# A change to a kernel

A Trainium2 kernel in Tile. Each change is traced through the code before it is run; then its result is given, and at the end why.

## The inputs

The reference program's inputs, by name, type and shape:

~~~text
x: float32 [6250, 160]
src: int32 [100000]
dst: int32 [100000]
edge_attr_10: float32 [100000, 10]
edge_attr_12: float32 [100000, 12]
edge_attr_3: float32 [100000, 3]
edge_attr_4: float32 [100000, 4]
edge_attr_64: float32 [100000, 64]
edge_attr_8: float32 [100000, 8]
node_vec1: float32 [6250, 1]
node_vec1_n2: float32 [6250, 1]
node_vec1_n3: float32 [6250, 1]
L0_gnn_W_sc0: float32 [64, 64]
L0_gnn_W_sc1: float32 [32, 32]
L0_gnn_W_l1_0: float32 [64, 64]
L0_gnn_W_l1_1: float32 [32, 32]
L0_gnn_W_fc1: float32 [12, 100]
L0_gnn_W_fc2: float32 [100, 192]
L0_gnn_W_l2_0: float32 [96, 64]
L0_gnn_W_l2_1: float32 [96, 32]
L1_gnn_Ws_sc_a: float32 [64, 64]
L1_gnn_Wv_sc_a: float32 [32, 32]
L1_gnn_Ws_sc_c: float32 [64, 64]
L1_gnn_Wv_sc_c: float32 [32, 32]
L1_gnn_Ws_l1_a: float32 [64, 64]
L1_gnn_Wv_l1_a: float32 [32, 32]
L1_gnn_Ws_l1_c: float32 [64, 64]
L1_gnn_Wv_l1_c: float32 [32, 32]
L1_gnn_W_fc1: float32 [10, 100]
L1_gnn_W_fc2: float32 [100, 192]
L1_gnn_Ws_l2_a: float32 [96, 96]
L1_gnn_Wv_l2_a: float32 [96, 96]
L1_gnn_Ws_l2_c: float32 [96, 96]
L1_gnn_Wv_l2_c: float32 [96, 96]
L1_gnn_Ws_l3: float32 [96, 64]
L1_gnn_Wv_l3: float32 [96, 32]
L2_gnn_W_skip0: float32 [64, 96]
L2_gnn_W_skip1: float32 [32, 32]
L2_gnn_W_nl0: float32 [64, 64]
L2_gnn_W_nl1: float32 [32, 32]
L2_gnn_W_fc1: float32 [64, 64]
L2_gnn_W_fc2: float32 [64, 224]
L2_gnn_W_out_s: float32 [96, 96]
L2_gnn_W_out_v: float32 [128, 32]
L3_gnn_sc_w0: float32 [64, 64]
L3_gnn_sc_w1: float32 [32, 32]
L3_gnn_lin1_w0: float32 [64, 64]
L3_gnn_lin1_w1: float32 [32, 32]
L3_gnn_fc_w1: float32 [8, 64]
L3_gnn_fc_w2: float32 [64, 192]
L3_gnn_lin2_w0: float32 [96, 64]
L3_gnn_lin2_w1: float32 [96, 32]
L3_gnn_lin3_w: float32 [96, 1]
~~~

## The kernel

This version passes the check below. Parts that the changes do not touch are left out, as marked.

~~~python
import math
from contextlib import ExitStack
import numpy as np
import concourse.bass as bass
import concourse.tile as tile
from concourse import mybir
from concourse._compat import with_exitstack
from concourse.bass import ds
F32 = mybir.dt.float32
BF16 = mybir.dt.bfloat16
I32 = mybir.dt.int32
AF = mybir.ActivationFunctionType
# ... lines 13 to 18 left out
P = 128
NT = (N + P - 1) // P
NB = 7
JM = E // P
JR = E - JM * P
JC = JM + 1
SC = 11
NCHUNK = JM // SC
T = 832
CH = 8
G = 4
# ... lines 30 to 35 left out
C_X = math.cos(math.pi / 8)
I3 = 1.0 / math.sqrt(3.0)
LAYERS = (
# ... lines 39 to 43 left out
BN = 120
BK = (N + BN - 1) // BN
LASTN = N - (BK - 1) * BN
S = 16
LASTS = 2
EP = E + S * P
EVERY, LO, UP = slice(None), slice(0, 64), slice(64, 96)
@with_exitstack
def general(ctx: ExitStack, tc: tile.TileContext, a: dict, out: bass.AP, x_raw):
    nc = tc.nc
    const = ctx.enter_context(tc.tile_pool(name="g_const", bufs=1))
    dram = ctx.enter_context(tc.tile_pool(name="g_dram", bufs=1, space=DRAM))
# ... lines 56 to 58 left out
    skip = {li: dram.tile([NT // NB, P, NB, w], F32, name=f"g_skip{li}") for li, w in ((2, 192), (3, 160))}
# ... lines 60 to 75 left out
        st = stat.tile([P, 6], F32, name="bst")
# ... lines 77 to 108 left out
    for b in range(NT // NB):
        t0, t1 = b * NB, min((b + 1) * NB, NT - 1)
# ... lines 111 to 116 left out
    before = srt.tile([P, P], F32, name="before")
    nc.vector.tensor_scalar(before, jp, 0.0, None, op0=ALU.is_gt)
# ... lines 119 to 125 left out
    def sort(key, row, loc, base, tag):
# ... lines 127 to 155 left out
        past = srt.tile([NT - 1, T], F32, name="past")
        nc.vector.tensor_scalar(past, tile_no[: NT - 1, :], ends_c[: NT - 1, :], None, op0=ALU.is_ge)
        pb = srt_ps.tile([1, 2, 512], F32, name="ps_base")
        for s in range(2):
            nc.tensor.matmul(pb[:, s, : T // 2], lhsT=ones[: NT - 1, 0:1],
                             rhs=past[:, s * T // 2 : (s + 1) * T // 2], start=True, stop=True)
        width = 96 + 3 * (LAYERS[0]["mv"] if tag == "dst" else LAYERS[2]["mv"])
        nc.vector.tensor_scalar(base.rearrange("p (s t) -> p s t", s=2), pb[:, :, : T // 2],
# ... lines 164 to 174 left out
        slot = hi
        nc.vector.tensor_copy(slot, pos)
        nc.vector.tensor_scalar(row, slot, 10, 10, op0=ALU.arith_shift_right,
                                op1=ALU.logical_shift_left)
        part = srt.tile([P, JC], I32, name="part")
        nc.vector.tensor_scalar(part, slot, P - 1, 3, op0=ALU.bitwise_and,
                                op1=ALU.logical_shift_left)
        nc.vector.tensor_tensor(row, row, part, ALU.bitwise_or)
        nc.vector.tensor_scalar(part, slot, 7, CH - 1, op0=ALU.arith_shift_right,
                                op1=ALU.bitwise_and)
        nc.vector.tensor_tensor(row, row, part, ALU.bitwise_or)
    def scatter(rec, rec_in, width, row, idx, loc, i_idx, i_loc, tag, extra=None):
        for c in range(NCHUNK + 1):
            j0, n, rows = (c * SC, SC, P) if c < NCHUNK else (JM, 1, JR)
# ... lines 189 to 192 left out
            else:
                nc.sync.dma_start(st[:rows, 0:1, :], rec_in[JM * P : E, :].rearrange(
                    "(p j) c -> p j c", j=1))
            nc.scalar.copy(st[:rows, :n, i_idx].bitcast(I32), idx[:rows, j0 : j0 + n])
            nc.scalar.copy(st[:rows, :n, i_loc], loc[:rows, j0 : j0 + n])
            if extra is not None:
                extra(st, rows, j0, n)
            for j in range(n):
                d = nc.gpsimd.indirect_dma_start(
                    out=rec, out_offset=bass.IndirectOffsetOnAxis(
                        ap=row[:rows, j0 + j : j0 + j + 1], axis=0),
                    in_=st[:rows, j, :], in_offset=None)
                tc.declare_no_dep(d.ins, group=tag, reason="each edge has a row of its own")
                tc.add_to_no_dep_group(tag, d.ins)
                yield
    with tc.tile_pool(name="g_srt1", bufs=1) as srt1:
# ... lines 209 to 211 left out
        for _ in scatter(rec1, a["rec1"], R1, row1, key_src, loc1, IDX1, LOC1, "rec1"):
            pass
# ... lines 214 to 222 left out
    nc.vector.tensor_mul(rhat, rhat, rn[:, :, None].to_broadcast([P, JC, 3]))
    sort_stack.close()
    def unit_vectors(st, rows, j0, n):
        nc.scalar.copy(st[:rows, :n, 0:3], rhat[:rows, j0 : j0 + n, :])
        nc.scalar.copy(st[:rows, :n, 3:5], rhat[:rows, j0 : j0 + n, 0:2])
    rec2_writes = scatter(rec2, a["rec2"], R2, row2, key_dst, loc2, IDX2, LOC2, "rec2", unit_vectors)
    wp = ctx.enter_context(tc.tile_pool(name="g_weights", bufs=1))
    every, lo, up = slice(None), slice(0, 64), slice(64, 96)
    def weight(li, name, *scales):
        w = a[f"L{li}_{name}"]
        t = wp.tile(list(w.shape), F32, name=f"g_w_{name}")
# ... lines 234 to 237 left out
    def weights_in(li):
        if li == 0:
            return (weight(0, "as", (every, slice(0, 64), 1 / 8), (every, slice(64, 128), C_S / 8)),
                    weight(0, "av", (every, slice(0, 96), 32 ** -0.5),
                           (every, slice(96, 192), C_S * 32 ** -0.5)))
        if li == 1:
            return (weight(1, "as", (every, slice(128, 256), C_S)),
                    weight(1, "av", (every, slice(192, 384), C_S)))
# ... lines 246 to 250 left out
        if li in (0, 3):
# ... lines 252 to 254 left out
    def weights_out(li):
        if li == 0:
            f = C_X * 96 ** -0.5 * 8 ** -0.5
            return (weight(0, "os", (lo, every, f), (up, every, f * I3)),
                    weight(0, "ov", (every, every, f)))
        if li == 1:
            return (weight(1, "os", (every, every, C_X)), weight(1, "ov", (every, every, C_X)),
                    weight(1, "ms", (lo, every, 1 / 4), (up, every, I3 / 4)),
                    weight(1, "mv", (every, every, 1 / 4)))
        if li == 2:
            return (weight(2, "os", (every, every, 1 / 32)),
                    weight(2, "ov", (lo, every, 3 ** 0.5 / 32), (up, every, 1 / 32),
                           (slice(96, 128), every, 1.5 ** 0.5 / 32)))
        f, g = 96 ** -0.5 / 4, 0.1 * 96 ** -0.5 / 4
        angle = slice(64, 65)
        return (weight(3, "os", (lo, lo, f), (up, lo, f * I3), (lo, angle, g), (up, angle, g * I3)),
                weight(3, "ov", (every, every, f)))
# ... lines 272 to 275 left out
    def nodes_in(li, b, w, wk, pp):
        TW = LAYERS[li]["tw"]
        as_, av_ = w
        bt = slice(b * NB, (b + 1) * NB)
# ... lines 280 to 283 left out
        tb = wk.tile([P, NB, TW], F32, name="tb")
        SW = {2: 192, 3: 160}.get(li)
        sk = wk.tile([P, NB, SW], F32, name="sk") if SW else None
        for i in range(NB):
# ... lines 288 to 303 left out
            if li == 1:
# ... lines 305 to 308 left out
                nc.scalar.activation(tb[:, i, :], pa[:, 0, :160], AF.Copy, scale=attr(0, t))
# ... lines 310 to 316 left out
            mix(pa, 0, 64, 0, TW - 64, 0)
            sw = as_.shape[1] - 64
            mix(pa, TW, sw, 64, 96, TW - 64)
            own = pa[:, TW : TW + sw + 96]
            if li == 2:
                nc.scalar.copy(tb[:, i, :], pa[:, :TW])
                nc.vector.tensor_copy(sk[:, i, :], own)
                continue
            nc.scalar.activation(tb[:, i, :], pa[:, :TW], AF.Copy, scale=attr(0, t))
            if li == 0:
                nc.vector.scalar_tensor_tensor(xt, own, attr(0, t), xt, op0=ALU.mult, op1=ALU.add)
            else:
                nc.vector.tensor_scalar(sk[:, i, :], own, attr(0, t), None, op0=ALU.mult)
        nc.sync.dma_start(batch(table[li], b), tb)
        if sk is not None:
            nc.sync.dma_start(skip[li][b], sk)
    def edges(li, acc, filler):
        cfg = LAYERS[li]
        K, H, W, per, MV, TW = (cfg[k] for k in ("k", "h", "w", "per", "mv", "tw"))
        AW = 96 + 3 * MV
# ... lines 337 to 339 left out
        es = ExitStack()
        lp = es.enter_context(tc.tile_pool(name=f"g_ld{li}", bufs=3))
        wk = es.enter_context(tc.tile_pool(name=f"g_edge{li}", bufs=2))
        p_t = es.enter_context(tc.tile_pool(name=f"g_p_t{li}", bufs=1, space=PSUM))
        p_w = es.enter_context(tc.tile_pool(name=f"g_p_w{li}", bufs=2, space=PSUM))
        def part_a(c, half, rt, fc):
            g0 = half * G
            ge = lp.tile([P, G, TW], F32, name="ge")
            for g in range(G):
                nc.gpsimd.indirect_dma_start(
                    out=ge[:, g, :], out_offset=None, in_=table[li],
                    in_offset=bass.IndirectOffsetOnAxis(
                        ap=rt[:, g0 + g, i_idx : i_idx + 1].bitcast(I32), axis=0))
# ... lines 353 to 357 left out
            nc.scalar.copy(ft, pf)
# ... lines 359 to 365 left out
            pw = p_w.tile([P, G, 256], F32, name="pw")
            for g in range(G):
                nc.tensor.matmul(pw[:, g, :W], lhsT=hh[:, g, :], rhs=w2, start=True, stop=True)
            return c, g0, rt, ge, pw
        def part_b(c, g0, rt, ge, pw):
            gs = slice(g0, g0 + G)
            oh = wk.tile([P, G, P], F32, name="oh")
            nc.vector.tensor_tensor(oh, iota1[:, None, :].to_broadcast([P, G, P]),
                                    rt[:, gs, i_loc : i_loc + 1].to_broadcast([P, G, P]),
                                    ALU.is_equal)
            msg = wk.tile([P, G, AW], F32, name="msg")
            mvec = msg[:, :, 96:].rearrange("p g (c m) -> p g c m", c=3)
            e0 = ge[:, :, 0:64]
            e1 = ge[:, :, 64:160].rearrange("p g (c u) -> p g c u", c=3)
            y0 = None if li == 2 else rt[:, gs, 0:1]
            yv = rt[:, gs, 0:3] if li == 2 else rt[:, gs, 1:4]
            yv32 = yv[:, :, :, None].to_broadcast([P, G, 3, 32])
            tt = nc.vector.tensor_tensor
            t1 = wk.tile([P, G, 2, 64], F32, name="t1")
            if li == 2:
                tt(msg[:, :, 0:64], pw[:, :, 0:64], e0, ALU.mult)
                tt(t1[:, :, 1, :], pw[:, :, 64:128], e0, ALU.mult)
            else:
                tt(t1, pw[:, :, 0:128].rearrange("p g (k u) -> p g k u", k=2),
                   e0[:, :, None, :].to_broadcast([P, G, 2, 64]), ALU.mult)
                tt(msg[:, :, 0:64], t1[:, :, 0, :], y0.to_broadcast([P, G, 64]), ALU.mult)
            tt(mvec[:, :, :, 0:64], t1[:, :, 1:2, :].to_broadcast([P, G, 3, 64]),
               yv[:, :, :, None].to_broadcast([P, G, 3, 64]), ALU.mult)
            pr = wk.tile([P, G, 3, 32], F32, name="pr")
            tt(pr, e1, yv32, ALU.mult)
            dot = wk.tile([P, G, 32], F32, name="dot")
            nc.vector.tensor_reduce(dot, pr.rearrange("p g c u -> p g u c"), AX.X, ALU.add)
            tt(msg[:, :, 64:96], pw[:, :, 160:192], dot, ALU.mult)
            if li == 2:
                tt(mvec[:, :, :, 64:96], e1, pw[:, :, None, 128:160].to_broadcast([P, G, 3, 32]),
                   ALU.mult)
                e5 = ge[:, :, 64:224].rearrange("p g (c u) -> p g c u", c=5)
                y5 = rt[:, gs, 0:5]
                cr = wk.tile([P, G, 3, 32], F32, name="cr")
                tt(cr, e5[:, :, 1:4, :], y5[:, :, 2:5, None].to_broadcast([P, G, 3, 32]), ALU.mult)
                tt(pr, e5[:, :, 2:5, :], y5[:, :, 1:4, None].to_broadcast([P, G, 3, 32]), ALU.mult)
                tt(cr, cr, pr, ALU.subtract)
                tt(mvec[:, :, :, 96:128], cr, pw[:, :, None, 192:224].to_broadcast([P, G, 3, 32]),
                   ALU.mult)
            else:
                wy = wk.tile([P, G, 32], F32, name="wy")
                tt(wy, pw[:, :, 128:160], y0.to_broadcast([P, G, 32]), ALU.mult)
                tt(mvec[:, :, :, 64:96], e1, wy[:, :, None, :].to_broadcast([P, G, 3, 32]), ALU.mult)
            t0 = c * CH + g0
            _, at = nc.values_load_multi_w_load_instructions(
                base[0:1, t0 : t0 + G], engines=[mybir.EngineType.DVE], min_val=0,
                max_val=(NT - 1) * AW,
                skip_runtime_bounds_check_because="a count of at most NT - 1 bucket ends, times AW")
            for g in range(G):
                pg = p_t.tile([P, AW], F32, name="pg", bufs=2)
                nc.tensor.matmul(pg, lhsT=oh[:, g, :], rhs=msg[:, g, :], start=True, stop=True)
                s = acc[:, ds(at[g], AW)]
                nc.vector.tensor_add(s, s, pg)
        pending = None
        for c in range(T // CH):
            rt = lp.tile([P, CH, width], F32, name="rt")
            nc.sync.dma_start(rt, rec[c * CH * P : (c + 1) * CH * P, :].rearrange(
                "(p g) c -> p g c", g=CH))
            fc = wk.tile([P, CH * K], F32, name="fc")
            nc.scalar.copy(fc.rearrange("p (g k) -> p g k", g=CH),
                           rt[:, :, cfg["fe"] : cfg["fe"] + K])
            for half in range(CH // G):
                got = part_a(c, half, rt, fc)
                if pending is not None:
                    part_b(*pending)
                pending = got
                filler()
        part_b(*pending)
        es.close()
# ... lines 440 to 443 left out
    def nodes_out(li, b, acc, w, wk, pp):
        MV = LAYERS[li]["mv"]
        AW = 96 + 3 * MV
        sk = None
        if li >= 2:
            sk = wk.tile([P, NB, 192 if li == 2 else 160], F32, name="sk_out")
            nc.sync.dma_start(sk, skip[li][b])
# ... lines 451 to 453 left out
        for i in range(NB):
            t = b * NB + i
            nk, deep = (2, 1) if li == 1 else (1, 2)
# ... lines 457 to 462 left out
            pt = pp.tile([MV, 4, nk, P], F32, name="pt_out", bufs=deep)
            for k in range(4):
                rows = 96 if k == 0 else MV
                o = t * AW + (0 if k == 0 else 96 + (k - 1) * MV)
                if li == 1:
                    nc.tensor.matmul(pt[:, k], lhsT=acc[:, o : o + rows], rhs=dg, start=True, stop=True)
                else:
                    nc.tensor.transpose(pt[:rows, k, 0, :], acc[:, o : o + rows], ident)
            at = wk.tile([MV, 4, nk, P], F32, name="at")
            if MV > 96:
                nc.scalar.copy(at[:96, 0:1], pt[:96, 0:1])
                nc.scalar.copy(at[:, 1:4], pt[:, 1:4])
            else:
                nc.scalar.copy(at, pt)
# ... lines 477 to 503 left out
            if li == 2:
                os_ = wk.tile([P, 192], F32, name="os_")
                nc.vector.tensor_add(os_, po[:, :192], sk[:, i, :])
# ... lines 507 to 510 left out
                nc.vector.tensor_mul(vec3(gv[:, 64:]), natural(os_[:, 96:]),
                                     sg[:, 64:96, None].to_broadcast([P, 32, 3]))
# ... lines 513 to 523 left out
        mid = float(np.float32(two_pi - hi))
# ... lines 525 to 535 left out
        pi = float(np.nextafter(np.float32(math.pi), np.float32(0)))
# ... lines 537 to 540 left out
        for k, part in enumerate((sk, conv)):
            nc.vector.tensor_mul(part, part, cs[:, k].to_broadcast([P, NB, 160]))
# ... lines 543 to 549 left out
    def no_filler():
        pass
    def rec2_filler():
        for _ in range(2):
            next(rec2_writes, None)
    acc, acc_width, acc_stack = None, 0, ExitStack()
    for li in range(5):
        with tc.tile_pool(name=f"g_nodes{li}", bufs=2) as wk, \
                tc.tile_pool(name=f"g_nodes_ps{li}", bufs=2, space=PSUM) as pp:
            w_out = weights_out(li - 1) if li > 0 else None
            w_in = weights_in(li) if li < 4 else None
            for b in range(NT // NB):
                if li > 0:
                    nodes_out(li - 1, b, acc, w_out, wk, pp)
# ... lines 564 to 568 left out
        if width != acc_width:
# ... lines 570 to 572 left out
            pool = acc_stack.enter_context(tc.tile_pool(name=f"g_acc{li}", bufs=1, side="right"))
            acc, acc_width = pool.tile([P, width], F32, name="acc"), width
        cut = width // 2 if li > 0 else width
        nc.vector.memset(acc[:, :cut], 0.0)
        if cut < width:
            nc.gpsimd.memset(acc[:, cut:], 0.0)
        edges(li, acc, rec2_filler if li < 2 else no_filler)
        if li == 1:
            for _ in rec2_writes:
                pass
    acc_stack.close()
@with_exitstack
def gnn_kernel(ctx: ExitStack, tc: tile.TileContext, a: dict, out: bass.AP):
    nc = tc.nc
    shared = ctx.enter_context(tc.tile_pool(name="shared", bufs=1))
    dram = ctx.enter_context(tc.tile_pool(name="dram", bufs=1, space=DRAM))
# ... lines 589 to 591 left out
    with tc.If(irregular != 0) as arms:
        general(tc, a, out, x_raw)
    with arms.Else():
        f.layers()
class Fast:
# ... lines 597 to 603 stand in the diff
        self.skip = {li: dram.tile([BK, BN, w], F32, name=f"skip{li}") for li, w in ((2, 192), (3, 160))}
    def prologue(self):
        nc, tc, a, sh = self.nc, self.tc, self.a, self.shared
        jp = sh.tile([P, P], I32, name="jp")
        nc.gpsimd.iota(jp, pattern=[[1, P]], base=0, channel_multiplier=-1)
        self.ident = sh.tile([P, P], F32, name="ident")
        nc.vector.tensor_scalar(self.ident, jp, 0.0, None, op0=ALU.is_equal)
        self.before = sh.tile([P, P], F32, name="before")
        nc.vector.tensor_scalar(self.before, jp, 0.0, None, op0=ALU.is_gt)
# ... lines 613 to 625 left out
        es = ExitStack()
        pro = es.enter_context(tc.tile_pool(name="pro", bufs=1))
        pro_ps = es.enter_context(tc.tile_pool(name="pro_ps", bufs=1, space=PSUM))
# ... lines 629 to 640 left out
        step = 9
        for b in range(0, BK - 1, step):
            b1 = min(b + step, BK - 1)
# ... lines 644 to 656 left out
        for i, name in enumerate(("dst", "src")):
# ... lines 658 to 660 left out
            for b in range(BK):
                hit = pro.tile([P, JC], BF16, name="hit", bufs=4)
                nc.vector.tensor_scalar(hit, ids[name], float(b), None, op0=ALU.is_equal)
                if name == "src":
                    junk = pro.tile([P, JC], BF16, name="junk", bufs=2)
                    nc.scalar.activation(junk, hit, AF.Copy, accum_out=count[:, b : b + 1])
# ... lines 667 to 697 left out
        nc.vector.scalar_tensor_tensor(self.off, ends, -1.0, po[:, 0, :], op0=ALU.add, op1=ALU.add)
        with tc.tile_pool(name="nodes0", bufs=2) as wk, \
                tc.tile_pool(name="nodes0_ps", bufs=4, space=PSUM) as pp:
            w = self.weights_in(0, wk)
            live = []
# ... lines 703 to 709 stand in the diff
    def weight(self, pool, li, name, *scales):
        w = self.a[f"L{li}_{name}"]
        t = pool.tile(list(w.shape), F32, name=f"w{li}_{name}")
        self.nc.sync.dma_start(t, w)
        for r, c, f in scales:
            self.nc.vector.tensor_scalar(t[r, c], t[r, c], f, None, op0=ALU.mult)
        return t
    def weights_in(self, li, p):
        w, q = self.weight, 32 ** -0.5
        if li == 0:
            return (w(p, 0, "as", (EVERY, slice(0, 64), 1 / 8), (EVERY, slice(64, 128), C_S / 8)),
                    w(p, 0, "av", (EVERY, slice(0, 96), q), (EVERY, slice(96, 192), C_S * q)))
        if li == 1:
            return (w(p, 1, "as", (EVERY, slice(128, 256), C_S)),
                    w(p, 1, "av", (EVERY, slice(192, 384), C_S)))
        if li == 2:
            return w(p, 2, "as"), w(p, 2, "av")
        return w(p, 3, "as", (EVERY, EVERY, 1 / 8)), w(p, 3, "av", (EVERY, EVERY, q))
    def weights_edge(self, li, p):
# ... lines 729 to 731 left out
        both = ((EVERY, EVERY, k ** -0.5),), ((EVERY, EVERY, h ** -0.5),)
        s1, s2 = both if li in (0, 3) else ((), ())
        w1, w2 = self.a[f"L{li}_w1r"], self.weight(p, li, "w2y", *s2)
        t = p.tile([P, h], F32, name=f"w{li}_w1r")
        for r in range(4):
            self.nc.sync.dma_start(t[32 * r : 32 * r + k, :], w1)
        for r in range(4):
            for rows, c, f in s1:
                q = slice(32 * r, 32 * r + k)
                self.nc.vector.tensor_scalar(t[q, c], t[q, c], f, None, op0=ALU.mult)
# ... lines 742 to 750 stand in the diff
                first, last = w(p, 1, f"m{n}t"), w(p, 1, f"o{n}")
                ps = pp.tile([96, 2 * width], F32, name="ps_w", tag="node")
                for k in range(2):
# ... lines 754 to 771 stand in the diff
        ve.tensor_scalar(s.bitcast(I32), v.bitcast(I32), 1, None, op0=ALU.arith_shift_right)
        ve.tensor_scalar(y.bitcast(I32), s.bitcast(I32), -1.0, float(0x5F3759DF), op0=ALU.mult, op1=ALU.add)
        ve.tensor_scalar(h, v, -0.5, None, op0=ALU.mult)
        one = y.shape[-1] == 1
        for _ in range(3):
# ... lines 777 to 784 left out
    def nodes_in(self, li, b, w, wk, pp):
        nc = self.nc
        TW = LAYERS[li]["tw"]
        as_, av_ = w
        xt = self.x[:BN, b, :]
        st = wk.tile([BN, 6], F32, name="bst")
# ... lines 791 to 803 stand in the diff
        if nk == 2:
# ... lines 805 to 823 stand in the diff
                                 (TW, sw, 64 * nk, 0, as_), (TW + sw, 96, (TW - 64) * nk, 1, av_)):
            rows = 64 if row == 0 else 96
# ... lines 826 to 832 stand in the diff
        if li in (0, 3):
            nc.scalar.activation(tb, pa[:, :TW], AF.Copy, scale=z)
# ... lines 835 to 852 stand in the diff
        xt = self.x[:BN, b, :]
        if li >= 2:
            sk = wk.tile([BN, 192 if li == 2 else 160], F32, name="sk_out")
# ... lines 856 to 887 stand in the diff
        if li < 2:
            if li == 1:
                am = wk.tile([BN, 2], F32, name="am")
                nc.vector.tensor_scalar(am, self.nvec[:BN, 0:2, b], self.attr(2, b), None, op0=ALU.mult)
            pv = po[:, v0 : v0 + 3 * nv].rearrange("p (c k w) -> p k w c", c=3, k=nk)
            for k in range(nk):
# ... lines 894 to 900 stand in the diff
            os_ = wk.tile([BN, 192], F32, name="os_")
# ... lines 902 to 914 stand in the diff
        nc.vector.tensor_scalar(ang, po[:, 160:161], z, None, op0=ALU.mult)
        nc.vector.tensor_scalar(conv[:, :64], po[:, :64], z, None, op0=ALU.mult)
        nc.vector.tensor_scalar(vec(conv[:, 64:]), natural(po[:, 64:160]), z, None, op0=ALU.mult)
        two_pi, hi = 2 * math.pi, 6.28125
        mid = float(np.float32(two_pi - hi))
        turns = wk.tile([BN, 1], F32, name="turns")
        nc.vector.tensor_scalar(turns, ang, 1 / two_pi, None, op0=ALU.mult)
        nc.vector.tensor_scalar(turns, turns, 12582912.0, None, op0=ALU.add)
        nc.vector.tensor_scalar(turns, turns, 12582912.0, None, op0=ALU.subtract)
        for part in (hi, mid, two_pi - hi - mid):
            nc.vector.scalar_tensor_tensor(ang, turns, -part, ang, op0=ALU.mult, op1=ALU.add)
        red = wk.tile([BN, 2], F32, name="red")
        nc.vector.tensor_scalar(red[:, 0:1], ang, math.pi / 2, None, op0=ALU.add)
        nc.vector.tensor_scalar(turns, red[:, 0:1], math.pi, -two_pi, op0=ALU.is_gt, op1=ALU.mult)
        nc.vector.tensor_add(red[:, 0:1], red[:, 0:1], turns)
        nc.vector.tensor_copy(red[:, 1:2], ang)
        pi = float(np.nextafter(np.float32(math.pi), np.float32(0)))
# ... lines 932 to 943 stand in the diff
        nc.vector.memset(pos, 0.0)
        for b in range(BK):
            hit = wk.tile([P, JC], BF16, name="hit2", bufs=2)
            nc.vector.tensor_scalar(hit, self.src_b, float(b), None, op0=ALU.is_equal)
# ... lines 948 to 950 left out
            yield
            nc.vector.tensor_mul(cum, cum, hit)
            nc.vector.tensor_add(pos, pos, cum)
            yield
        nc.vector.tensor_copy(row, pos)
        yield
    def scatter(self, wk, row, key_dst, src_f, rhat):
# ... lines 958 to 960 left out
        def stage(c):
            j0, n, rows = chunks[c]
            st = wk.tile([P, SC, R2], F32, name="st", bufs=4)
            if rows == P:
                nc.sync.dma_start(st, a["rec2"][0 : JM * P, :].rearrange(
                    "(p j) c -> p j c", j=JM)[:, j0 : j0 + n, :])
            else:
                nc.sync.dma_start(st[:rows, 0:1, :], a["rec2"][JM * P : E, :].rearrange(
                    "(p j) c -> p j c", j=1))
            staged.append(st)
        for c, (j0, n, rows) in enumerate(chunks):
            while len(staged) < min(c + 3, len(chunks)):
                stage(len(staged))
            st, js = staged[c], slice(j0, j0 + n)
            nc.scalar.copy(st[:rows, :n, IDX2].bitcast(I32), key_dst[:rows, js])
            nc.scalar.copy(st[:rows, :n, LOC2], src_f[:rows, js])
            nc.scalar.copy(st[:rows, :n, 0:3], rhat[:rows, js, :])
            nc.scalar.copy(st[:rows, :n, 3:5], rhat[:rows, js, 0:2])
            yield
            for j in range(n):
                d = nc.gpsimd.indirect_dma_start(
                    out=self.rec2, out_offset=bass.IndirectOffsetOnAxis(
                        ap=row[:rows, j0 + j : j0 + j + 1], axis=0),
                    in_=st[:rows, j, :], in_offset=None)
                tc.declare_no_dep(d.ins, group="rec2", reason="each edge has a row of its own")
                tc.add_to_no_dep_group("rec2", d.ins)
                yield
    def sort_by_source(self, wk):
# ... lines 989 to 1005 left out
        yield
        nc.scalar.copy(src_f, row)
        nc.vector.tensor_mul(sq, rhat, rhat)
        nc.vector.tensor_reduce(n2, sq, AX.X, ALU.add)
        yield
        rn = sq[:, :, 0]
        self.inv_sqrt(rn, n2, sq[:, :, 1], sq[:, :, 2])
        nc.vector.tensor_mul(rhat, rhat, rn[:, :, None].to_broadcast([P, JC, 3]))
        yield
        yield from self.positions(wk, row)
        self.sorted_now = True
        yield from self.scatter(wk, row, key_dst, src_f, rhat)
    def layers(self):
        tc, nc = self.tc, self.nc
        es = ExitStack()
        wp = es.enter_context(tc.tile_pool(name="weights", bufs=1))
        sort_stack = ExitStack()
# ... lines 1023 to 1030 stand in the diff
                    pass
                sort_stack.close()
            self.edges(li, wp)
        es.close()
    def filler(self, li):
        if li < 2:
            for _ in range(3 if self.sorted_now else 2):
                next(self.sort, None)
    def edges(self, li, wp):
        nc, tc = self.nc, self.tc
        cfg = LAYERS[li]
        K, H, W, MV, TW = (cfg[k] for k in ("k", "h", "w", "mv", "tw"))
        AW = 96 + 3 * MV
        two = li == 2
        es = ExitStack()
        ld = es.enter_context(tc.tile_pool(name=f"ld{li}", bufs=4))
        gp = es.enter_context(tc.tile_pool(name=f"ge{li}", bufs=8))
        wk = es.enter_context(tc.tile_pool(name=f"edge{li}", bufs=2))
        nk = es.enter_context(tc.tile_pool(name=f"node{li}", bufs=1))
        p_w = es.enter_context(tc.tile_pool(name=f"p_w{li}", bufs=2, space=PSUM))
        p_h = es.enter_context(tc.tile_pool(name=f"p_h{li}", bufs=1, space=PSUM))
        p_g = es.enter_context(tc.tile_pool(name=f"p_g{li}", bufs=1, space=PSUM))
        p_n = es.enter_context(tc.tile_pool(name=f"p_n{li}", bufs=1, space=PSUM))
# ... lines 1054 to 1056 left out
        tt = nc.vector.tensor_tensor
        def slots(b):
            return S if b < BK - 1 else LASTS
        groups = [(b, g) for b in range(BK) for g in range(0, slots(b), G)]
        data, hid, gath, pws = {}, {}, {}, {}
        starts = self.start2 if two else self.start1
        def load(b):
            s = slots(b)
            at = nc.values_load(starts[0:1, b : b + 1], engines=[mybir.EngineType.SP], min_val=0, max_val=E,
                                skip_runtime_bounds_check_because="a count of edges, of which there are E")
            if two:
                rt = ld.tile([P, S, R2], F32, name="rt")
                nc.sync.dma_start(rt[:, :s, :], self.rec2[ds(at, s * P), :].rearrange("(p s) c -> p s c", s=s))
                loc = ld.tile([P, S], F32, name="loc")
                nc.vector.tensor_scalar(loc[:, :s], rt[:, :s, LOC2], float(-BN * b), None, op0=ALU.add)
                data[b] = rt, None, loc
                return
            rt = ld.tile([P, S, 8], F32, name="rt")
            nc.sync.dma_start(rt[:, :s, :], self.a["rec0"][ds(at, s * P), :].rearrange("(p s) c -> p s c", s=s))
# ... lines 1076 to 1080 left out
            nc.vector.tensor_scalar(loc[:, :s], rt[:, :s, 5].bitcast(I32), float(-BN * b), None, op0=ALU.add)
            data[b] = rt, ft, loc
        def hidden(b, half):
            s, (_, ft, _) = slots(b), data[b]
# ... lines 1085 to 1091 left out
            for r in range(two_q):
                q = slice(32 * (2 * half + r), 32 * (2 * half + r) + K)
# ... lines 1094 to 1097 left out
        def transposed(b, g):
            rt, _, _ = data[b]
            n = min(G, slots(b))
            fc = wk.tile([P, G, 64], F32, name="fc")
            nc.scalar.copy(fc[:, :n], rt[:, g : g + n, FE2 : FE2 + 64])
# ... lines 1103 to 1107 left out
            nc.scalar.copy(ft[:, : n // 2], pf[:, : n // 2])
            hid[b, g] = ft
        def hidden2(b, g):
            ft = hid.pop((b, g))
            n = min(G, slots(b))
# ... lines 1113 to 1119 left out
        def gather(b, g):
            rt, _, _ = data[b]
            ge = gp.tile([P, G, TW], F32, name="ge")
            for k in range(min(G, slots(b))):
                idx = rt[:, g + k, IDX2 : IDX2 + 1] if two else rt[:, g + k, 4:5]
# ... lines 1125 to 1127 left out
            gath[b, g] = ge
        def edge_weights(b, g):
            n = min(G, slots(b))
            rt = data[b][0]
            pw = p_w.tile([P, G, 256], F32, name="pw")
# ... lines 1133 to 1173 stand in the diff
                e5 = ge[:, :, 64:224].rearrange("p g (c u) -> p g c u", c=5)
                y5 = rt[:, gs, 0:5]
                cr = wk.tile([P, G, 3, 32], F32, name="cr")[:, :n]
                tt(cr, e5[:, :, 1:4, :], y5[:, :, 2:5, None].to_broadcast([P, n, 3, 32]), ALU.mult)
# ... lines 1178 to 1191 stand in the diff
                yield from self.nodes_in(li + 1, b, w_in, nk, p_n)
        AHEAD = 6
        live, pg = [], None
        loaded = 0
        def prepare(i):
# ... lines 1197 to 1200 left out
            while loaded < min(b + 2, BK):
# ... lines 1202 to 1206 left out
        if two:
# ... lines 1208 to 1214 left out
        for i, (b, g) in enumerate(groups):
            prepare(i + AHEAD)
            if g == 0:
                pg = p_g.tile([BN, AW], F32, name="pg")
            if two and i + 2 < len(groups):
                transposed(*groups[i + 2])
            if not two and b + 1 < BK:
                for r in {0: (0,), 8: (1,)}.get(g, ()):
                    hidden(b + 1, r)
            if i + 1 < len(groups):
# ... lines 1225 to 1240 stand in the diff
    k = np.zeros((u, 3, n, len(copies)) if last else (u, 3, len(copies), n), w.dtype)
    for i, c in enumerate(copies):
        if last:
            k[:, c, :, i] = w
        else:
            k[:, c, i, :] = w
    return k.reshape(u * 3, len(copies) * n)
def _on_tiles(w, per):
    k, h = w.shape
    d = np.zeros((per, k, per, h), w.dtype)
# ... lines 1251 to 1253 left out
def _layout(inputs):
    i = {k: np.asarray(v) for k, v in inputs.items()}
    a = {"x": i["x"], "src": i["src"], "dst": i["dst"], "ea3": i["edge_attr_3"]}
    blank = np.zeros((E, 2), np.float32)
    a["rec1"] = np.concatenate([i["edge_attr_4"], i["edge_attr_12"], i["edge_attr_10"],
                                i["edge_attr_8"], blank], axis=1)
    a["rec2"] = np.concatenate([i["edge_attr_3"], blank, i["edge_attr_64"], blank, blank[:, :1]], axis=1)
    nv = np.zeros((3, NT * P), np.float32)
# ... lines 1262 to 1264 left out
    def w(li, name):
        return i[f"L{li}_gnn_{name}"]
    def cols(*ws):
        return np.concatenate(ws, axis=1)
    oc, on = _on_components, lambda m: _on_components(m, last=True)
    a["L0_as"] = cols(w(0, "W_l1_0"), w(0, "W_sc0"))
    a["L0_av"] = cols(oc(w(0, "W_l1_1")), on(w(0, "W_sc1")))
    a["L0_os"], a["L0_ov"] = w(0, "W_l2_0"), w(0, "W_l2_1")
    a["L1_as"] = cols(w(1, "Ws_l1_a"), w(1, "Ws_l1_c"), w(1, "Ws_sc_a"), w(1, "Ws_sc_c"))
    a["L1_av"] = cols(oc(w(1, "Wv_l1_a")), oc(w(1, "Wv_l1_c")), on(w(1, "Wv_sc_a")), on(w(1, "Wv_sc_c")))
    a["L1_ms"] = cols(w(1, "Ws_l2_a"), w(1, "Ws_l2_c"))
    a["L1_mv"] = cols(w(1, "Wv_l2_a"), w(1, "Wv_l2_c"))
    a["L1_os"], a["L1_ov"] = w(1, "Ws_l3"), w(1, "Wv_l3")
    a["L2_as"] = cols(w(2, "W_nl0"), w(2, "W_skip0"))
    a["L2_av"] = cols(oc(w(2, "W_nl1"), (0, 1, 2, 0, 1)), oc(w(2, "W_skip1")))
    a["L2_os"], a["L2_ov"] = w(2, "W_out_s"), w(2, "W_out_v")
    a["L3_as"] = cols(w(3, "lin1_w0"), w(3, "sc_w0"))
    a["L3_av"] = cols(oc(w(3, "lin1_w1")), on(w(3, "sc_w1")))
    a["L3_os"] = cols(w(3, "lin2_w0"), w(3, "lin3_w"))
    a["L3_ov"] = w(3, "lin2_w1")
    for li, (f1, f2) in enumerate((("W_fc1", "W_fc2"),) * 3 + (("fc_w1", "fc_w2"),)):
        a[f"L{li}_w1"] = _on_tiles(w(li, f1), LAYERS[li]["per"])
        a[f"L{li}_w2"] = w(li, f2)
    nb = np.zeros((3, BK * BN), np.float32)
    nb[:, :N] = nv[:, :N]
    a["nvec_b"] = nb.reshape(3, BK, BN).transpose(2, 0, 1)
    rec0 = np.zeros((EP, 8), np.float32)
    rec0[:E, 0:4] = i["edge_attr_4"]
    rec0.view(np.int32)[:E, 4] = i["src"]
    rec0.view(np.int32)[:E, 5] = i["dst"]
    rec0.view(np.int32)[E:, 5] = 1 << 20
    a["rec0"] = rec0
    for li, name in ((0, "edge_attr_12"), (1, "edge_attr_10"), (3, "edge_attr_8")):
        ft = np.zeros((LAYERS[li]["k"], EP), np.float32)
        ft[:, :E] = i[name].T
        a[f"ft{li}"] = ft
    for li, f1, f2 in ((0, "W_fc1", "W_fc2"), (1, "W_fc1", "W_fc2"), (3, "fc_w1", "fc_w2")):
# ... lines 1302 to 1308 stand in the diff
    import concourse.bacc as _bacc
    from concourse.bass_utils import run_bass_kernel_spmd as _run
    nc = _bacc.Bacc("TRN2", target_bir_lowering=False, num_devices=1)
    arrays, args = {}, {}
# ... lines 1313 to 1321 left out
~~~

## The check

Each version is built for the chip and then run in the instruction-level simulator with its race detector on. The run must end, and the outputs must be finite and agree with the reference within bounds. A version can fail by a data race, a semaphore race, a deadlock, NaN or inf, wrong values, a read of memory that it has not written, or a refusal by the build. The simulator fills memory that was never written with NaN and refuses most reads of bytes that still belong to an earlier tile. Tile gives a tile its slot at its first write; tiles of one tag take their slots in the order in which the code first writes them, while other ready work may be reordered; a deadlock over slots is found when the kernel is built.

## Change 1, to the kernel above

~~~diff
--- before.py
+++ after.py
@@ -597,7 +597,6 @@
     def __init__(self, tc, a, out, shared, dram, x_raw):
         self.tc, self.nc, self.a, self.out = tc, tc.nc, a, out
         self.shared = shared
-        self.delay = 0
         self.x = x_raw.rearrange("p (t d) -> p t d", d=160)
         self.rec2 = dram.tile([EP, R2], F32, name="rec2")
         self.table = [dram.tile([BK * BN, c["tw"]], F32, name=f"table{i}") for i, c in enumerate(LAYERS)]
@@ -703,7 +702,7 @@
             for b in range(BK + 4):
                 if b < BK:
                     live.append(self.nodes_in(0, b, w, wk, pp))
-                live = [g for g in live if not any(next(g, True) for _ in range(3))]
+                live = [g for g in live if not any(next(g, None) is None for _ in range(3))]
         es.close()
         return nc.values_load(flag[0:1, 0:1], min_val=0, max_val=1 << 24,
                               skip_runtime_bounds_check_because="a count of edges and buckets")
@@ -742,9 +741,11 @@
         return t, w2
     def weights_out(self, li, p, pp):
         w = self.weight
+        def scalars(c, f):
+            return [(slice(r, r + 32), c, f * (I3 if r == 0 else 1.0)) for r in (0, 32, 64)]
         if li == 0:
             f = C_X * 96 ** -0.5 * 8 ** -0.5
-            return (w(p, 0, "os", (LO, EVERY, f), (UP, EVERY, f * I3)), w(p, 0, "ov", (EVERY, EVERY, f)))
+            return (w(p, 0, "osr", *scalars(EVERY, f)), w(p, 0, "ov", (EVERY, EVERY, f)))
         if li == 1:
             got = []
             for n, width in (("s", 64), ("v", 32)):
@@ -754,18 +755,18 @@
                     self.nc.tensor.matmul(ps[:, k * width : (k + 1) * width], lhsT=first[:, k * 96 : (k + 1) * 96],
                                           rhs=last, start=True, stop=True)
                 t = p.tile([96, 2 * width], F32, name=f"w1_{n}")
-                rows = ((LO, C_X / 4), (UP, C_X * I3 / 4)) if n == "s" else ((EVERY, C_X / 4),)
-                for r, f in rows:
+                rows = scalars(EVERY, C_X / 4) if n == "s" else ((EVERY, EVERY, C_X / 4),)
+                for r, _, f in rows:
                     self.nc.vector.tensor_scalar(t[r, :], ps[r, :], f, None, op0=ALU.mult)
                 got.append(t)
             return tuple(got)
         if li == 2:
-            return (w(p, 2, "os", (EVERY, EVERY, 1 / 32)),
+            return (w(p, 2, "osr", (EVERY, EVERY, 1 / 32)),
                     w(p, 2, "ov", (LO, EVERY, 3 ** 0.5 / 32), (UP, EVERY, 1 / 32),
                       (slice(96, 128), EVERY, 1.5 ** 0.5 / 32)))
         f, g = 96 ** -0.5 / 4, 0.1 * 96 ** -0.5 / 4
         angle = slice(64, 65)
-        return (w(p, 3, "os", (LO, LO, f), (UP, LO, f * I3), (LO, angle, g), (UP, angle, g * I3)),
+        return (w(p, 3, "osr", *scalars(LO, f), *scalars(angle, g)),
                 w(p, 3, "ov", (EVERY, EVERY, f)))
     def inv_sqrt(self, y, v, s, h):
         ve = self.nc.vector
@@ -791,13 +792,11 @@
         mv = wk.tile([BN, 2], F32, name="mv")
         nc.vector.bn_stats(st, xt)
         nc.vector.bn_aggr(mv, st)
-        yield
         v = wk.tile([BN, 4], F32, name="rstd")
         nc.vector.tensor_scalar(mv[:, 1:2], mv[:, 1:2], 1e-5, None, op0=ALU.add)
         r = v[:, 0:1]
         self.inv_sqrt(r, mv[:, 1:2], v[:, 1:2], v[:, 3:4])
         nc.vector.tensor_scalar(v[:, 2:3], mv[:, 0:1], r, -1.0, op0=ALU.mult, op1=ALU.mult)
-        yield
         hn = wk.tile([BN, 160], F32, name="hn")
         nc.scalar.activation(hn, xt, AF.Relu, bias=v[:, 2:3], scale=r)
         nk = 2 if li == 1 else 1
@@ -805,19 +804,18 @@
             hk = wk.tile([BN, 2, 160], F32, name="hk")
             for k in range(2):
                 nc.scalar.activation(hk[:, k, :], hn, AF.Copy, scale=self.attr(k, b))
-        for _ in range(self.delay + 1):
-            yield
+        yield "late"
         pt = pp.tile([96, nk, 2, BN], F32, name="pt_in", tag="node")
         for k in range(nk):
             h = hk[:, k, :] if nk == 2 else hn
             nc.tensor.transpose(pt[:64, k, 0, :], h[:, :64], self.ident[:BN, :BN])
             nc.tensor.transpose(pt[:, k, 1, :], h[:, 64:], self.ident[:BN, :BN])
-            yield
+            if k < nk - 1:
+                yield "slot"
         ht = wk.tile([96, nk, 2, BN], F32, name="ht")
         nc.scalar.copy(ht[:64, :, 0, :], pt[:64, :, 0, :])
         nc.scalar.copy(ht[:, :, 1, :], pt[:, :, 1, :])
-        for _ in range(self.delay):
-            yield
+        yield "group"
         sw = as_.shape[1] // nk - 64
         pa = pp.tile([BN, TW + sw + 96], F32, name="pa", tag="node")
         for o, n, s0, row, m in ((0, 64, 0, 0, as_), (64, TW - 64, 0, 1, av_),
@@ -826,7 +824,8 @@
             for k in range(nk):
                 nc.tensor.matmul(pa[:, o : o + n], lhsT=ht[:rows, k, row, :],
                                  rhs=m[:, s0 + k * n : s0 + (k + 1) * n], start=k == 0, stop=k == nk - 1)
-                yield
+            if o < TW + sw:
+                yield "slot"
         tb = wk.tile([BN, TW], F32, name="tb")
         own = pa[:, TW:]
         z = self.attr(0, b)
@@ -835,18 +834,19 @@
         else:
             nc.scalar.copy(tb, pa[:, :TW])
         nc.sync.dma_start(self.table[li][b * BN : (b + 1) * BN, :], tb)
+        if li >= 2:
+            sk = wk.tile([BN, sw + 96], F32, name="sk")
+            if li == 2:
+                nc.scalar.copy(sk, own)
+            else:
+                nc.scalar.activation(sk, own, AF.Copy, scale=z)
+            nc.sync.dma_start(self.skip[li][b], sk)
+            return
+        yield "vector"
         if li == 0:
             nc.vector.scalar_tensor_tensor(xt, own, z, xt, op0=ALU.mult, op1=ALU.add)
-        elif li == 1:
+        else:
             nc.vector.tensor_add(xt, xt, own)
-        else:
-            sk = wk.tile([BN, sw + 96], F32, name="sk")
-            if li == 2:
-                nc.vector.tensor_copy(sk, own)
-            else:
-                nc.vector.tensor_scalar(sk, own, z, None, op0=ALU.mult)
-            nc.sync.dma_start(self.skip[li][b], sk)
-        yield
     def nodes_out(self, li, b, acc, w, wk, pp):
         nc = self.nc
         MV = LAYERS[li]["mv"]
@@ -856,32 +856,30 @@
             nc.sync.dma_start(sk, self.skip[li][b])
         pt = pp.tile([MV, 4, BN], F32, name="pt_out", tag="node")
         for k in range(4):
-            rows, o = (96, 0) if k == 0 else (MV, 96 + (k - 1) * MV)
+            rows, o = (96, 3 * MV) if k == 0 else (MV, (k - 1) * MV)
             nc.tensor.transpose(pt[:rows, k, :], acc[:, o : o + rows], self.ident[:BN, :BN])
-            if k % 2:
-                yield
+            if k == 1 and li != 2:
+                yield "slot"
         at = wk.tile([MV, 4, BN], F32, name="at")
         if MV > 96:
             nc.scalar.copy(at[:96, 0:1], pt[:96, 0:1])
             nc.scalar.copy(at[:, 1:4], pt[:, 1:4])
         else:
             nc.scalar.copy(at, pt)
-        for _ in range(self.delay):
-            yield
+        yield "late" if li == 2 else "group"
         nk = 2 if li == 1 else 1
         v0 = 96 if li == 2 else 64 * nk
         nv = 32 * nk
         po = pp.tile([BN, v0 + 3 * nv + 1], F32, name="po", tag="node")
         nc.tensor.matmul(po[:, :v0], lhsT=at[:96, 0, :], rhs=w[0][:, :v0], start=True, stop=True)
-        yield
         for c in range(3):
             nc.tensor.matmul(po[:, v0 + nv * c : v0 + nv * (c + 1)], lhsT=at[:, 1 + c, :], rhs=w[1],
                              start=True, stop=True)
-            if c < 2:
-                yield
+            if c == 0:
+                yield "slot"
         if li == 3:
             nc.tensor.matmul(po[:, 160:161], lhsT=at[:, 0, :], rhs=w[0][:, 64:65], start=True, stop=True)
-        yield
+        yield "vector"
         vec = lambda v: v.rearrange("p (w c) -> p w c", c=3)
         xs, xv = xt[:, :64], vec(xt[:, 64:])
         z = self.attr(0, b)
@@ -894,7 +892,6 @@
                 f = am[:, k : k + 1] if nk == 2 else z
                 nc.vector.scalar_tensor_tensor(xs, po[:, 64 * k : 64 * k + 64], f, xs, op0=ALU.mult, op1=ALU.add)
                 nc.vector.scalar_tensor_tensor(xv, pv[:, k], f, xv, op0=ALU.mult, op1=ALU.add)
-            yield
             return
         natural = lambda v: v.rearrange("p (c w) -> p w c", c=3)
         if li == 2:
@@ -902,13 +899,12 @@
             nc.vector.tensor_add(os_, po[:, :192], sk)
             sg = wk.tile([BN, 96], F32, name="sg")
             nc.scalar.activation(sg, os_[:, :96], AF.Sigmoid)
-            yield
+            yield "vector"
             gv = wk.tile([BN, 160], F32, name="gv")
             nc.vector.tensor_mul(gv[:, :64], os_[:, :64], sg[:, :64])
             nc.vector.tensor_mul(vec(gv[:, 64:]), natural(os_[:, 96:]),
                                  sg[:, 64:96, None].to_broadcast([BN, 32, 3]))
             nc.vector.tensor_add(xt, xt, gv)
-            yield
             return
         conv = wk.tile([BN, 160], F32, name="conv")
         ang = wk.tile([BN, 1], F32, name="ang")
@@ -932,12 +928,11 @@
         nc.vector.tensor_scalar(red, red, pi, -pi, op0=ALU.min, op1=ALU.max)
         cs = wk.tile([BN, 2], F32, name="cs")
         nc.scalar.activation(cs, red, AF.Sin)
-        yield
+        yield "vector"
         for k, part in enumerate((sk, conv)):
             nc.vector.scalar_tensor_tensor(xt, part, cs[:, k : k + 1], xt, op0=ALU.mult, op1=ALU.add)
         rows = BN if b < BK - 1 else LASTN
         nc.sync.dma_start(self.out[b * BN : b * BN + rows, :], xt[:rows])
-        yield
     def positions(self, wk, row):
         nc = self.nc
         pos = wk.tile([P, JC], F32, name="pos")
@@ -1023,8 +1018,8 @@
         srt = sort_stack.enter_context(tc.tile_pool(name="sort", bufs=1, side="right"))
         self.sorted_now = False
         self.sort = self.sort_by_source(srt)
-        self.delay = 2
-        es.enter_context(tc.manual_schedule(engines={mybir.EngineType.PE}))
+        es.enter_context(tc.manual_schedule(engines={
+            mybir.EngineType.PE, mybir.EngineType.DVE, mybir.EngineType.Activation}))
         for li in range(4):
             if li == 2:
                 for _ in self.sort:
@@ -1133,41 +1128,40 @@
             for k in range(n):
                 hh = hid[b, g][:, k % 2, k // 2, :] if two else hid[b][:, g + k, :]
                 nc.tensor.matmul(pw[:, k, :W], lhsT=hh, rhs=w2, start=True, stop=True)
-                if k % 2:
-                    step()
-            wy = None
             if not two:
-                wy = wk.tile([P, G, 96], F32, name="wy")
+                ws = wk.tile([P, G, 192], F32, name="ws")
                 for k in range(n):
-                    nc.scalar.activation(wy[:, k, :], pw[:, k, 0:96], AF.Copy, scale=rt[:, g + k, 0:1])
-            pws[b, g] = pw, wy
-        def messages(b, g, pg):
+                    nc.scalar.activation(ws[:, k, 0:96], pw[:, k, 0:96], AF.Copy, scale=rt[:, g + k, 0:1])
+                nc.scalar.copy(ws[:, :n, 96:192], pw[:, :n, 96:192])
+                pw = ws
+            pws[b, g] = pw
+        def messages(b, g):
             n = min(G, slots(b))
             rt, _, loc = data[b]
-            pw, wy = pws.pop((b, g))
+            pw = pws.pop((b, g))[:, :n]
             ge = gath.pop((b, g))[:, :n]
-            pw = pw[:, :n]
             gs = slice(g, g + n)
             oh = wk.tile([P, G, BN], F32, name="oh", bufs=3)
             tt(oh[:, :n], self.iota[:, None, :].to_broadcast([P, n, BN]),
                loc[:, gs, None].to_broadcast([P, n, BN]), ALU.is_equal)
-            msg = wk.tile([P, G, AW], F32, name="msg", bufs=3)[:, :n]
-            mvec = msg[:, :, 96:].rearrange("p g (c m) -> p g c m", c=3)
+            msg = wk.tile([P, G, AW + 64], F32, name="msg", bufs=3)[:, :n]
+            mvec = msg[:, :, 0 : 3 * MV].rearrange("p g (c m) -> p g c m", c=3)
             e0 = ge[:, :, 0:64]
             e1 = ge[:, :, 64:160].rearrange("p g (c u) -> p g c u", c=3)
             yv = rt[:, gs, 0:3] if two else rt[:, gs, 1:4]
-            t1 = wk.tile([P, G, 64], F32, name="t1")[:, :n]
+            t1 = msg[:, :, AW : AW + 64]
             pr = wk.tile([P, G, 3, 32], F32, name="pr")[:, :n]
             dot = wk.tile([P, G, 32], F32, name="dot")[:, :n]
             by3 = lambda v, u: v[:, :, None, :].to_broadcast([P, n, 3, u])
             y32 = yv[:, :, :, None].to_broadcast([P, n, 3, 32])
-            w0, w1_, w3, wv = ((pw[:, :, 0:64], pw[:, :, 64:128], pw[:, :, 160:192], pw[:, :, 128:160]) if two
-                               else (wy[:, :n, 0:64], pw[:, :, 96:160], pw[:, :, 160:192], wy[:, :n, 64:96]))
+            wv = pw[:, :, 128:160] if two else pw[:, :, 64:96]
             tt(pr, e1, y32, ALU.mult)
             nc.vector.tensor_reduce(dot, pr.rearrange("p g c u -> p g u c"), AX.X, ALU.add)
-            tt(t1, w1_, e0, ALU.mult)
-            tt(msg[:, :, 64:96], w3, dot, ALU.mult)
-            tt(msg[:, :, 0:64], w0, e0, ALU.mult)
+            w01 = pw[:, :, 0:128] if two else pw
+            w01 = w01.rearrange("p g (k u) -> p g k u", k=2)[:, :, :, 0:64]
+            tt(msg[:, :, AW - 64 : AW + 64].rearrange("p g (k u) -> p g k u", k=2), w01,
+               e0[:, :, None, :].to_broadcast([P, n, 2, 64]), ALU.mult)
+            tt(msg[:, :, 3 * MV : 3 * MV + 32], pw[:, :, 160:192], dot, ALU.mult)
             tt(mvec[:, :, :, 0:64], by3(t1, 64), yv[:, :, :, None].to_broadcast([P, n, 3, 64]), ALU.mult)
             tt(mvec[:, :, :, 64:96], e1, by3(wv, 32), ALU.mult)
             if two:
@@ -1178,14 +1172,23 @@
                 tt(pr, e5[:, :, 2:5, :], y5[:, :, 1:4, None].to_broadcast([P, n, 3, 32]), ALU.mult)
                 tt(cr, cr, pr, ALU.subtract)
                 tt(mvec[:, :, :, 96:128], cr, by3(pw[:, :, 192:224], 32), ALU.mult)
-            for k in range(n):
-                nc.tensor.matmul(pg, lhsT=oh[:, k, :], rhs=msg[:, k, :], start=g + k == 0,
+            return oh, msg
+        def sums(b, g, pg, oh, msg):
+            for k in range(min(G, slots(b))):
+                nc.tensor.matmul(pg, lhsT=oh[:, k, :], rhs=msg[:, k, :AW], start=g + k == 0,
                                  stop=g + k == slots(b) - 1)
-                step()
-        def step():
-            for _ in range(2 if len(live) > 1 else 1):
-                if live and next(live[0], True):
-                    live.pop(0)
+                go_on("slot", *(("late",) if k >= 2 else ()))
+        def go_on(*where):
+            for n in list(live):
+                if n[1] in where:
+                    n[1] = next(n[0], None)
+                    if n[1] is None:
+                        live.remove(n)
+        def next_group():
+            go_on("vector")
+            for n in live:
+                if n[1] == "group":
+                    n[1] = "slot"
         def nodes(b, acc):
             yield from self.nodes_out(li, b, acc, w_out, nk, p_n)
             if li < 3:
@@ -1225,16 +1228,19 @@
                 edge_weights(*groups[i + 1])
             if two and i + 2 < len(groups):
                 hidden2(*groups[i + 2])
-            messages(b, g, pg)
+            got = messages(b, g)
+            next_group()
+            sums(b, g, pg, *got)
             if g + G >= slots(b):
                 acc = wk.tile([BN, AW], F32, name="acc")
                 nc.scalar.copy(acc, pg)
-                live.append(nodes(b, acc))
+                live.append([nodes(b, acc), "group"])
                 data.pop(b - 1, None)
             self.filler(li)
-        for n in live:
-            for _ in n:
-                pass
+        while live:
+            next_group()
+            for _ in range(4):
+                go_on("slot", "late")
         es.close()
 def _on_components(w, copies=(0, 1, 2), last=False):
     u, n = w.shape
@@ -1302,7 +1308,10 @@
         a[f"L{li}_w1r"] = w(li, f1)
         v = w(li, f2)
         a[f"L{li}_w2y"] = cols(v[:, 0:64], v[:, 128:160], v[:, 64:128], v[:, 160:192])
-    a["L1_mst"] = cols(w(1, "Ws_l2_a").T, w(1, "Ws_l2_c").T)
+    turned = lambda m: np.concatenate([m[64:], m[:64]])
+    a["L1_mst"] = cols(turned(w(1, "Ws_l2_a")).T, turned(w(1, "Ws_l2_c")).T)
+    for li in (0, 2, 3):
+        a[f"L{li}_osr"] = turned(a[f"L{li}_os"])
     a["L1_mvt"] = cols(w(1, "Wv_l2_a").T, w(1, "Wv_l2_c").T)
     return {k: np.ascontiguousarray(v) for k, v in a.items()}
 def kernel(**inputs):
~~~

### Trace

**Step 1. Inventory, in diff order.**
- `__init__`: `self.delay` is removed.
- Prologue: the loop stops a generator when `next(g, None) is None`.
- `weights_out`: reads the `osr` arrays and scales in 32-row slices. `w1_s` gets the same slices.
- `nodes_in`: yields become strings. PSUM `pt_in` and `pa` (tag "node") are unchanged. `sk` moves to the Scalar engine.
- `nodes_out`: scalars are read at `3 * MV`, vectors at `(k - 1) * MV`. Yields are renamed and some dropped.
- `layers`: `manual_schedule` now covers PE, DVE and Activation.
- `edge_weights`: `ws` `[P, G, 192]` replaces `wy` and also holds columns 96:192.
- `messages`: `msg` grows by 64 columns and `t1` lives inside it. Matmuls move to `sums`.
- `step` becomes `go_on` and `next_group`. The main loop and the drain change.
- `_layout`: adds `turned`, `osr`, and a turned `L1_mst`.

**Step 2. Prologue.** Do string yields break the termination test? For `li == 0`, `nk` is 1, giving late, group, slot, slot, slot, vector, then the end. At three per round, a generator ends in its third round. `range(BK + 4)` leaves spare rounds. PSUM has `bufs=4`. In round r, `pa` of r-2 is read first, then `pa` of r-1, `pt` of r and `pa` of r are in use. Four slots suffice.

**Step 3. Weights.** Does row order match? `turned` puts old rows 64:96 at 0:32 and old 0:64 at 32:96. `scalars` multiplies by `I3` only at `r == 0`. The accumulator holds `dot` products at 3MV:3MV+32 and scalars at AW-64:AW, where AW-64 = 3MV+32. The orders agree. For layer 1, `turned(...).T` orders the columns of `first`, which become rows of `ps`. Layer 3 scales columns 0:64 and 64, covering its 65 columns. Slices start at 0, 32 and 64. `general` still reads `os`, which stays in `a`.

**Step 4. Message columns.** With `two`, `pw[:, :, 0:128]` splits as 64+64, giving w0 and w1. Otherwise `ws` of 192 splits as 96+96, cut to 0:64, giving columns 0:64 (w0 times y0) and 96:160 (w1). `w2y` is ordered w0, wv, w1, w3, so wv is 64:96 and w3 160:192. The output at AW-64:AW+64 splits into scalars and `t1`. The vector engine op has one PSUM input at most (`pw` when `two`, beside SBUF `ge`), within the limit the Trainium skill's PSUM page states. `rhs=msg[:, k, :AW]` is 480 columns at MV = 128, below 512. All AW columns are written: 0:3MV, +32, +64.

**Step 5. `ws` slots.** `edge_weights(i+1)` precedes `messages(i)`, so two are live with `bufs=2`. `ws` of i-1 was last read in `messages(i-1)`, earlier in order. That closes. Space: `ws` adds 3072 bytes, `msg` 3072, `t1` gives back 2048; the total cannot be formed from the printed pools.

**Step 6. Node pipeline in the steady state, li = 0.** Block b is appended as "group" after its g = 12.
- Group 1: k=0 transposes 0 and 1 into `pt_out`; k=1 transposes 2 and 3, copies `at`, yields "group".
- Group 2: k=0 writes `po` (`:v0`, c=0), "slot"; k=1 writes c=1,2, "vector".
- Group 3: `go_on("vector")` reads `po`, runs the statistics, "late"; k=2 and k=3 do `pt_in` (nk=2) and `ht`, "group".
- Group 4: k=0..3 write the four parts of `pa`; `tb`; "vector".
- Group 5: `go_on("vector")` reads `pa` and the generator ends, before "group" becomes "slot" for b+1.

So `p_n`, with `bufs=1` and tag "node", never holds two users. The same count for li=2 (late, slot, vector, vector, late, group, four parts) and li=3 ends by group 4. The steady state is clean.

**Step 7. The end of the block list.** Does the single slot still have one user there? `slots(BK - 1)` is `LASTS = 2`, so the last block is one group, and `sums` runs k = 0, 1 only. Let A be the generator of block BK-2 and B that of BK-1. In that last group `next_group` retires BK-3 and turns A to "slot". For li = 0, k=0 writes `pt_out` part one; k=1 finishes it, copies `at`, and A yields "group". Then `live.append([nodes(b, acc), "group"])` adds B.

Drain, first trip: `next_group()` has no "vector", and
`if n[1] == "group": n[1] = "slot"` applies to both A and B. First `go_on("slot", "late")`, over `list(live)`:
- A: `po = pp.tile(..., tag="node")`, matmuls `:v0` and c=0, `yield "slot"`.
- B: `pt = pp.tile([MV, 4, BN], ..., tag="node")`, transposes k=0 and 1, `yield "slot"`.

Second `go_on`: A issues its matmuls for c=1 and c=2 into `po`, "vector". B issues transposes 2 and 3.

A's `po` is read by DVE only in the next `next_group()`.

**Step 8. Is the overlap closed by a second slot or by reordering?** `p_n` is opened with `bufs=1`, and neither tile passes `bufs`, so both share one slot. B's first transpose needs `po` of A released, which depends on all accessors of `po`, among them A's matmuls c=1,2 and the DVE reads. `manual_schedule` includes PE, so A's c=1,2 matmuls stand behind B's transposes in PE order. The transpose waits for the release, and the release waits for matmuls behind the transpose. That is a cycle on PE. The removed drain, `for n in live: for _ in n: pass`, finished A before B, and the removed `step` touched only `live[0]`.

**Step 9. Other layers.** Layer 0 already meets the cycle, independent of timing. For li=2, A is at "late" after the last group, and the first drain `go_on` again writes A's `po`, then B's `pt_out`.

**Step 10. Remaining places.** `sk` moved to the Scalar engine reads `pa` before the generator ends, which is ordered. Lines 1054 to 1056 are left out; the `p_n` line itself is printed.

**Step 11. Weighing.** Layout, weights and the steady-state schedule hold. The one fault is the drain, where two generators interleave over the single PSUM slot of tag "node" with PE order fixed. It is certain on every schedule and is met while the kernel is built, before any value is computed. The expected result is a slot deadlock in `edges` of layer 0.

Verdict before the run: it deadlocks (chance of passing: 6 in 100).

### Result

The version deadlocked.

~~~text
DeadlockException: Deadlock detected!
Tile pt_out_87943 (needed by I-87944, InstMatmult from kernel.py::860) is waiting for a slot of tag 'node' of pool 'p_n0' (bufs=1); all of that tag's slots are held by po_87940.
Tile rt_88578 (needed by I-88579, InstDMACopy from kernel.py::1070) is waiting for a slot of tag 'rt' (without tag= or offset=, a tile's tag is its name) of pool 'ld1' (bufs=4); all of that tag's slots are held by rt_88111, rt_88123, rt_88187, rt_88347.
Tile st_88935 (needed by I-88936, InstDMACopy from kernel.py::960) is waiting for a slot of tag 'st' (without tag= or offset=, a tile's tag is its name) of pool 'sort' (bufs=4); all of that tag's slots are held by st_87696, st_87898, st_88402, st_88663.
If the tiles on a line above must be live at the same time, raise bufs= for their tag or give some of them another tag.
  line 1327, in kernel: with tile.TileContext(nc) as tc:
~~~

## Trying a fix

Steps 7 and 8 found this: pt_out_87943 (I-87944, line 860) is B's, po_87940 is A's, both in 'node' of p_n0 (bufs=1). The ld1 rt and sort st waits are likely consequences. The repair must finish A before B starts; the drain alone mixes them.

~~~diff
--- before.py
+++ after.py
@@ -1238,8 +1238,7 @@
                 data.pop(b - 1, None)
             self.filler(li)
-        while live:
-            next_group()
-            for _ in range(4):
-                go_on("slot", "late")
+        for n, _ in live:
+            for _ in n:
+                pass
         es.close()
 def _on_components(w, copies=(0, 1, 2), last=False):
~~~

Each generator now reads its last PSUM tile before the next one writes pt_out, so one slot suffices in all four layers, and PE, DVE and Activation order agree with the releases. The drain adds no tile. What remains is a second fault behind the first: the SBUF total with ws and the wider msg cannot be formed, and no value has been computed yet. The rest of the trace found the layout sound, so passing is likely. Chance of passing: 85 in 100.

The patched version passed the check.

The pass confirms that finishing each generator in turn cures the deadlock, and that the build found room for `ws` and the wider `msg`; the patched version was not run on a chip. "The repair must finish A before B starts" is too strong: the slot only needs B's tiles kept out while A holds it. The patch therefore adds more order than needed and gives up the interleaved drain: it is the drain of the kernel above again, with each generator taken out of its pair. The printed lines show no second place to mend.

## Why change 1 failed

One slot admits a new tile only after every access to the old one, so on an engine kept in written order no access to the held tile may stand behind the newcomer's first write. The message gives the slot and its holder, and `manual_schedule` gives the order. Before the change, `step` advanced only `live[0]` and the drain emptied each generator in turn.

On a chip. The build stops while the instructions are being ordered, so no program exists and nothing reaches a chip.

The trace in hindsight. The forecast was right, by the real cause. Step 7 decided it, with step 8 closing the cycle.

The patched version passes with the turned weights, the `msg` layout and the `ws` slots as change 1 wrote them, so these do not fail the check, though no run tested them one by one. Step 5 left the space total open because the pools are not all printed; the pass shows that it fits. Step 9's layer 2 cycle was never shown by a run: the failing build named only `p_n0` for the tag "node", and the patched drain no longer has that order.

To carry over. When generators that share a one-slot tag are advanced in turn on an engine kept in written order, trace the short last block and the drain as well as the steady state. Check that no access to the held tile stands behind another generator's first write, on that engine or through what the access waits for.
